# A change to a kernel

A Trainium2 kernel in raw Bass. Each change is traced through the code before it is run; then its result is given, and at the end why.

## The inputs

From the reference program:

~~~python
kernel_name = 'mk_gnn_preln_d4_gnn_r8_eb46f0'
~~~

The reference program's inputs, by name, type and shape:

~~~text
x: float32 [12500, 32]
src: int32 [400000]
dst: int32 [400000]
edge_attr_10: float32 [400000, 10]
edge_attr_3: float32 [400000, 3]
edge_attr_32: float32 [400000, 32]
edge_attr_4: float32 [400000, 4]
edge_attr_8: float32 [400000, 8]
edge_weight: float32 [400000]
L0_gnn_eps: float32 [1]
L1_gnn_W1: float32 [10, 16]
L1_gnn_W2: float32 [16, 896]
L3_gnn_fc_w1: float32 [8, 256]
L3_gnn_fc_w2: float32 [256, 256]
~~~

## The kernel

This version passes the check below. Parts that the changes do not touch are left out, as marked.

~~~python
from contextlib import ExitStack
import concourse.bass as bass
from concourse import mybir
F32 = mybir.dt.float32
BF16 = mybir.dt.bfloat16
I32 = mybir.dt.int32
ALU = mybir.AluOpType
ACT = mybir.ActivationFunctionType
AX = mybir.AxisListType
N, D, E = 12500, 32, 400000
P = 128
T = 5
GE = P * T
G = E // GE
NP, NJ = 125, N // 125
EJ = E // NP
UNROLL = 4
PEEL = G - (G - 2 * UNROLL + 3) // UNROLL * UNROLL
TRASH = P
WIN = 32
# ... lines 21 to 33 left out
EMB_ROWS = (EMB1 + EMB3) * T
SPLIT = 3
SUM1, MSG1 = 64, 96
EPS = 1e-5
TANH_GAIN = 1.593
class Group:
    def __init__(self, base, i=None):
        self.base, self.i = base, i
    def slot(self, n):
        return self.base % n
    def times(self, per, more=0):
        at = per * self.base + more
        return at if self.i is None else self.i * (per * UNROLL) + at
    def turn(self, n):
        at = self.base // n
        return at if self.i is None else self.i * (UNROLL // n) + at
def wait_count(eng, sem, count):
    if isinstance(count, int) and count <= 0:
        return
    eng.wait_ge(sem, count)
# ... lines 54 to 65 left out
class Sems:
    def __init__(self, nc, prefix):
        self.nc, self.prefix, self.made = nc, prefix, {}
# ... lines 69 to 78 left out
        sb = lambda name, shape, dt=F32: ctx.enter_context(nc.sbuf_tensor(name, shape, dt))
        zeros = sb("zeros", [P, 2 * D])
        vec = sb("vec", [NP, EJ * 3])
# ... lines 82 to 160 left out
        sb = lambda name, shape, dt=F32: ctx.enter_context(nc.sbuf_tensor(f"L{layer}_{name}", shape, dt))
# ... lines 162 to 246 left out
def edge_pass(nc, a, layer):
# ... lines 248 to 251 left out
    width = {"e32": 32, "unit": 3, "weight": 1, "e4": 4}
    emb = {1: EMB1, 3: EMB3}.get(layer)
# ... lines 254 to 257 left out
    with ExitStack() as ctx:
        sem = a["sems"][layer]
        sb = lambda name, shape, dt=F32: ctx.enter_context(nc.sbuf_tensor(f"g{layer}_{name}", shape, dt))
        ps = lambda name, shape, dt=F32: ctx.enter_context(nc.psum_tensor(f"g{layer}_{name}", shape, dt))
        idx = {n: [sb(f"i_{n}{s}", [P, T], I32) for s in range(UNROLL)] for n in ("src", "dst")}
# ... lines 263 to 266 left out
        msg = [sb(f"msg{s}", [P, T, D]) for s in range(2)] if layer != 2 else got["dst"]
# ... lines 268 to 270 left out
        earlier = sb("earlier", [P, T, P])
        idxf = sb("idxf", [P, T])
        repeat = sb("repeat", [P, T])
        before = sb("before", [P, P])
# ... lines 275 to 277 left out
        gathered = [sem(f"gathered{s}") for s in range(2)]
        scattered = [sem(f"scattered{s}") for s in range(2)]
        v, load_used, got_used, same_ready, slot_ready, msg_ready, sum_ready, summed_ready, const, const2, weights_in, weights_ready = (
# ... lines 281 to 293 left out
        if layer == 1:
            w1 = sb("w1", [EMB1, HID1])
            w2_in = sb("w2_in", [HID1, 7, MUL1, OUT1])
            w2 = sb("w2", [HID1, 1024])
            vec_w = sb("vec_w", [HID1, MUL1, OUT1])
            vec_w_ready = sem("vec_w_ready")
            ht = [sb(f"ht{s}", [HID1, GE]) for s in range(2)]
# ... lines 301 to 310 left out
            p_h = ps("p_h", [HID1, 1024])
            p_w = [ps(f"p_w{s}", [P, 1024]) for s in range(2)]
        if layer == 3:
            w1 = sb("w1", [EMB3, HID3])
            w2_in = sb("w2_in", [P, 2, 4, MUL3, MUL3])
            w2 = sb("w2", [P, 2, 256])
            ht = [sb(f"ht{s}", [P, 2, GE]) for s in range(2)]
# ... lines 318 to 320 left out
            prods = sb("prods", [P, T, 128])
# ... lines 322 to 326 left out
            p_h = [ps(f"p_h{k}", [P, 1024]) for k in range(2)]
            p_w = ps("p_w", [P, 3 * 512])
        if emb:
            h_mm, ht_ready, w_mm, w_used, red_ready, gate_ready = (
                sem(n) for n in ("h_mm", "ht_ready", "w_mm", "w_used", "red_ready", "gate_ready"))
# ... lines 332 to 358 left out
        def _(pool):
# ... lines 360 to 367 left out
            def gather(g):
# ... lines 369 to 373 left out
                for n in gathers:
                    for t in range(T):
# ... lines 376 to 378 left out
                        ).then_inc(gathered[s2], 16)
# ... lines 380 to 399 left out
            for s in range(2):
                pool.wait_ge(scattered[s], SCATTERED * ((G + 1 - s) // 2))
        @block.vector
        def _(dve):
# ... lines 404 to 430 left out
            def body(g):
# ... lines 432 to 457 left out
                dve.wait_ge(gathered[s2], g.turn(2) * GATHERED + GATHERED)
                if layer == 0:
                    link(vec.tensor_add(got["src"][s2][:], got["src"][s2][:], attr["e32"][s][:]))
                    vec.tensor_scalar_max(msg[s2][:], got["src"][s2][:], 0.0).then_inc(msg_ready, 1)
                    dve.wait_ge(msg_ready, g.times(1, 1))
# ... lines 463 to 466 left out
                if layer == 1:
# ... lines 468 to 474 left out
                    for t in range(T):
                        b = (g.base * T + t) % 2
                        dve.wait_ge(w_mm, g.times(T, t + 1))
                        vec.tensor_mul(prod[:, t, :].rearrange("p (o u) -> p o u", u=32), p_w[b][:, 0:768].rearrange("p (o u) -> p o u", u=32),
                                       spread(u32[:, t, :], [P, 24, 32], 1))
                        vec.tensor_tensor(prodv[:, t, :].rearrange("p (k w u) -> p k w u", w=8, u=16),
                                          spread(p_w[b][:, 768:896].rearrange("p (w u) -> p w u", u=16), [P, 3, 8, 16], 1),
                                          spread(v16[:, t, :, :].rearrange("p u k -> p k u"), [P, 3, 8, 16], 2), ALU.mult
                                          ).then_inc(w_used, 1)
                    dve.wait_ge(w_used, g.times(T, T))
                    vec.tensor_reduce(red[:], prod[:].rearrange("p t (o u) -> p t o u", u=32), AX.X, ALU.add).then_inc(red_ready, 1)
# ... lines 486 to 495 left out
                    vec.tensor_scalar_mul(msg[s2][:, :, 8:32], vout[:].rearrange("p t w k -> p t (w k)"), 0.25).then_inc(msg_ready, 1)
                    dve.wait_ge(msg_ready, g.times(1, 1))
                    vec.sem_inc(got_used)
                    vec.sem_inc(load_used)
                if layer == 3:
# ... lines 501 to 506 left out
                    dve.wait_ge(w_mm, g.times(1, 1))
                    pw = p_w[:, 0:1280].rearrange("p (t c) -> p t c", c=256)
# ... lines 509 to 516 left out
                    ins.then_inc(w_used, 1)
                    dve.wait_ge(w_used, g.times(1, 1))
# ... lines 519 to 524 left out
                    vec.tensor_add(msg[s2][:, :, 8:32].rearrange("p t (w k) -> p t w k", k=3), vout[:],
                                   rv[:].rearrange("p (t k) w -> p t w k", k=3)).then_inc(msg_ready, 1)
                    dve.wait_ge(msg_ready, g.times(1, 1))
# ... lines 528 to 535 left out
        def _(pe):
            def sum_repeats(g):
                s2 = g.slot(2)
                pe.wait_ge(same_ready, g.times(1, 1))
                if layer == 2:
                    pe.wait_ge(gathered[s2], g.turn(2) * GATHERED + GATHERED)
                else:
                    pe.wait_ge(msg_ready, g.times(1, 1))
# ... lines 544 to 551 left out
            def body(g):
                s, s2 = g.slot(UNROLL), g.slot(2)
                if layer == 1:
                    pe.wait_ge(loaded[s], g.turn(UNROLL) * LOADS + LOADS)
                    wait_count(pe, ht_ready, g.times(1))
# ... lines 557 to 559 left out
                    last.then_inc(h_mm, 1)
                    pe.wait_ge(ht_ready, g.times(1, 1))
                    for t in range(T):
# ... lines 563 to 565 left out
                        wait_count(pe, w_used, g.times(T, t - 1))
# ... lines 567 to 569 left out
                        last.then_inc(w_mm, 1)
                elif layer == 3:
                    pe.wait_ge(loaded[s], g.turn(UNROLL) * LOADS + LOADS)
                    wait_count(pe, ht_ready, g.times(1))
# ... lines 574 to 577 left out
                    last.then_inc(h_mm, 1)
                    if g.base >= 1:
                        sum_repeats(Group(g.base - 1, g.i))
                    pe.wait_ge(ht_ready, g.times(1, 1))
                    wait_count(pe, w_used, g.times(1))
# ... lines 583 to 586 left out
                    last.then_inc(w_mm, 1)
                else:
                    sum_repeats(g)
            if emb:
# ... lines 591 to 595 left out
            if emb:
                sum_repeats(Group(G - 1))
# ... lines 598 to 601 left out
        def _(act):
# ... lines 603 to 608 left out
            def body(g):
                s2 = g.slot(2)
                if layer == 1:
                    act.wait_ge(h_mm, g.times(1, 1))
                    wait_count(act, w_mm, g.times(T, -T))
                    nc.scalar.activation(ht[s2][:], p_h[:, 0:GE], ACT.Relu,
                                         scale=0.2 ** 0.5 / 4.0).then_inc(ht_ready, 1)
# ... lines 616 to 618 left out
                    wait_count(act, msg_ready, g.times(1, -1))
                    nc.scalar.activation(gate[s2][:], red[:, :, 0:16], ACT.Tanh, scale=1.0 / 32 ** 0.5).then_inc(gate_ready, 1)
                elif layer == 3:
                    act.wait_ge(h_mm, g.times(1, 1))
                    wait_count(act, w_mm, g.times(1, -1))
                    for k in range(2):
                        last = nc.scalar.activation(ht[s2][:, k, :], p_h[k][:, 0:GE], ACT.Relu,
                                                    scale=0.5 / 16.0 * (1.0 / 128.0) ** 0.5 / (E / N) ** 0.5)
                    last.then_inc(ht_ready, 1)
                    if g.base >= 1:
                        copy_sums(Group(g.base - 1, g.i))
                else:
                    copy_sums(g)
# ... lines 632 to 639 stand in the diff
    for step in range(WARM):
        body(plain(step))
    with eng.Fori(0, (G - WARM) // UNROLL) as i:
        for c in range(UNROLL):
            body(lambda k, c=c: Group(WARM + c - k, i))
    for step in range(G, G + DEPTH):
        body(plain(step))
assert (G - WARM) % UNROLL == 0 and WARM > DEPTH + UNROLL
def done(eng, sem, g):
    eng.wait_ge(sem, g.times(1, 1))
def free(eng, sem, g, slots):
    wait_count(eng, sem, g.times(1, 1 - slots))
# ... lines 652 to 656 left out
def window_setup(nc, a):
    with ExitStack() as ctx:
        sem = Sems(nc, "win")
        sb = lambda name, shape, dt=F32: ctx.enter_context(nc.sbuf_tensor(f"win_{name}", shape, dt))
        GP = G // NP
        dst = sb("dst", [NP, GP, GE], I32)
        row = sb("row", [NP, GP, GE], I32)
# ... lines 664 to 666 left out
        negrel = sb("negrel", [NP, GP, GE])
        rel_row = sb("rel_row", [NP, GP, GE], BF16)
        spans = sb("spans", [1, G])
# ... lines 670 to 690 left out
        def _(dve):
# ... lines 692 to 694 left out
            vec.tensor_reduce(low[:], dst[:], AX.X, ALU.min).then_inc(v, 1)
            vec.tensor_reduce(high[:], dst[:], AX.X, ALU.max).then_inc(v, 1)
# ... lines 697 to 699 left out
            vec.tensor_tensor(negrel[:], spread(low[:], [NP, GP, GE], 2), dst[:], ALU.subtract).then_inc(v, 1)
            vec.tensor_tensor(rel_row[:], row[:], spread(low[:], [NP, GP, GE], 2), ALU.subtract).then_inc(v, 1)
            dve.wait_ge(back, 32)
            vec.tensor_reduce(a["widest"][:], spans[:], AX.X, ALU.max).then_inc(widest_ready, 1)
    sem.clear()
def pair_setup(nc, a):
    CHUNKS, BLOCKS = 10, PAIRS // NP // 10
    PIECES = ((0, 2), (2, 4), (4, BLOCKS))
    GATHERED = 16 * BLOCKS
    with ExitStack() as ctx:
        sem = Sems(nc, "pair")
        sb, ps = tensors(nc, ctx, "pair")
# ... lines 712 to 788 left out
        def _(dve):
# ... lines 790 to 802 left out
            def search(c):
                dve.wait_ge(heads_in[c % 2], (c // 2 + 1) * GATHERED)
                link(vec.tensor_tensor(under[:], heads[c % 2][:], spread(node[:, blocks(c)], [NP, BLOCKS, HEADS], 2), ALU.is_lt))
                vec.tensor_reduce(place[:, blocks(c)], under[:], AX.X, ALU.add).then_inc(counted, 1)
# ... lines 807 to 811 left out
            def columns(c):
# ... lines 813 to 828 left out
                vec.scalar_tensor_tensor(row_f[s][:], inside[:], -float(OUTSIDE), row_f[s][:], ALU.mult, ALU.add).then_inc(split_ready, 1)
# ... lines 830 to 835 left out
            vec.tensor_reduce(total[:], count[:], AX.X, ALU.add).then_inc(total_ready, 1)
# ... lines 837 to 863 left out
def window_sums(nc, a, layer):
    with ExitStack() as ctx:
        sem = a["sems"][layer]
        PARTS, PJ = 4, NJ // 4
        p_all = ctx.enter_context(nc.psum_tensor(f"f{layer}_sums", [NP, NJ * D], F32)) if layer != 1 else None
# ... lines 869 to 874 left out
        rows = D if layer != 2 else 3 * D
        nodes = a["acc_t"][:, 0:N].rearrange("d (p j) -> d p j", j=NJ)
        @block.tensor
        def _(pe):
# ... lines 879 to 883 left out
            for c in range(PARTS):
                if c >= 2:
                    pe.wait_ge(taken, c - 1)
                for j in range(PJ):
                    bank, at = j // 7, j % 7 * 64
# ... lines 889 to 891 left out
            for c in range(PARTS):
                pe.wait_ge(taken, PARTS - 1 + c if c < 2 else PARTS + c - 1)
                for j in range(PJ):
                    bank, at = j // 16, j % 16 * D
# ... lines 896 to 899 left out
        def _(dve):
            vec = nc.vector
            if layer != 1:
                dve.wait_ge(turned, 1)
                vec.tensor_copy(a["sums_sb"][:], p_all[:]).then_inc(copied, 1)
# ... lines 905 to 908 left out
            for c in range(PARTS):
# ... lines 910 to 918 left out
                vec.tensor_reduce(mixed_sum[c % 2][:], mix[c % 2][:].rearrange("p j k (w u) -> p j k w u", u=8), AX.X, ALU.add).then_inc(mixed, 1)
                dve.wait_ge(mixed, c + 1)
                vec.tensor_copy(sums[:, c * PJ:(c + 1) * PJ, 8:D].rearrange("p j (w k) -> p j k w", k=3), mixed_sum[c % 2][:]).then_inc(copied, 1)
            for c in range(PARTS):
# ... lines 923 to 925 left out
                for bank in range(2):
                    j0, j1 = 16 * bank, min(16 * bank + 16, PJ)
                    own = p_part[:, c % 2, bank, 0:(j1 - j0) * D].rearrange("p (j d) -> p j d", d=D)
# ... lines 929 to 933 left out
def table_sums(nc, a, layer):
    with ExitStack() as ctx:
# ... lines 936 to 940 left out
        def _(sp):
            for t in range(T):
                sp.dma_start(parts[t][:], a["acc"][layer][t][0:N, :].rearrange("(p j) d -> p (j d)", p=NP)).then_inc(sums_in, 16)
# ... lines 944 to 949 left out
def clear_tables(nc, a, layer):
    with ExitStack() as ctx:
# ... lines 952 to 956 left out
        def _(pool):
            pool.memset(zeros[:], 0.0).then_inc(zeroed, 1)
        @block.sync
        def _(sp):
            sp.wait_ge(zeroed, 1)
            for rows in a["acc"][layer]:
                sp.dma_start(rows[0:N, :].rearrange("(p r) d -> p (r d)", p=NP), zeros[0:NP, :]).then_inc(zero_out, 16)
# ... lines 964 to 974 stand in the diff
        dist = self.dist[g.slot(2)]
        free(act, self.hot_ready, g, 2)
        for t in range(T):
# ... lines 978 to 999 stand in the diff
def window_pass_0(nc, a):
    LOADS, GATHERED = 16 * 3, 16 * T
    PIECES = ((0, 2), (2, 4), (4, 5))
# ... lines 1003 to 1009 stand in the diff
        rows = [sb(f"rows{s}", [P, T, D]) for s in range(UNROLL)]
        msg = [sb(f"msg{s}", [P, T, D]) for s in range(2)]
        pair = [sb(f"pair{s}", [P, PAIRS_G, 2]) for s in range(UNROLL)]
        hot_row = [sb(f"hot_row{s}", [P, PAIRS_G, P], BF16) for s in range(2)]
        hot_lo = [sb(f"hot_lo{s}", [P, PAIRS_G, SRC_LO], BF16) for s in range(2)]
        counts = [sb(f"counts{s}", [P, PAIRS_G, SRC_LO], BF16) for s in range(UNROLL)]
        emb = [sb(f"emb{s}", [EMB_ROWS, P]) for s in range(UNROLL)]
# ... lines 1017 to 1021 left out
        p_deg = ps("p_deg", [P, SRC_LO])
        p_count = ps("p_count", [P, 5, 512])
        p_iota = ps("p_iota", [P, P + SRC_LO])
        loaded = [sem(f"loaded{s}") for s in range(UNROLL)]
        idx_in = [sem(f"idx_in{s}") for s in range(UNROLL)]
        gathered = [sem(f"gathered{s}") for s in range(UNROLL)]
# ... lines 1028 to 1031 left out
        iota_ready, pair_hot_ready, count_mm, count_moved, added, msg_ready, zero_ready, deg_ready, deg_moved, deg_turned, deg_copied, deg_out = (
            sem(n) for n in ("iota_ready", "pair_hot_ready", "count_mm", "count_moved", "added", "msg_ready", "zero_ready",
# ... lines 1034 to 1036 left out
        def _(sp):
            def step(at):
                if g := at(0):
                    s, k = g.slot(UNROLL), g.times(1)
                    fetched(sp, gathered, g, GATHERED, UNROLL)
                    sp.nop(nofuse=True)
                    sp.dma_start(idx[s][:], pick(a["src"], k)).then_inc(idx_in[s], 16)
                    free(sp, msg_ready, g, UNROLL)
                    free(sp, w.hot_ready, g, UNROLL)
# ... lines 1046 to 1049 left out
                    sp.dma_start(emb[s][:], pick(a["emb_pack"], k)).then_inc(emb_in[s], 16)
# ... lines 1051 to 1060 left out
            for s in range(UNROLL):
                sp.wait_ge(stored[s], 32 * ((G + UNROLL - 1 - s) // UNROLL))
                sp.wait_ge(emb_out[s], 32 * ((G + UNROLL - 1 - s) // UNROLL))
# ... lines 1064 to 1076 left out
        def _(dve):
# ... lines 1078 to 1080 left out
            def step(at):
                if g := at(1):
# ... lines 1083 to 1087 left out
                    vec.tensor_copy(emb_parts[s][:, 0, :], emb[s][:]).then_inc(emb_high, 1)
# ... lines 1089 to 1092 left out
                    vec.tensor_sub(emb_rest[:], emb[s][:], emb_parts[s][:, 0, :]).then_inc(emb_left, 1)
# ... lines 1094 to 1098 left out
                    vec.tensor_add(rows[s][:], rows[s][:], edge[s][:]).then_inc(added, 1)
# ... lines 1100 to 1102 left out
                    vec.tensor_scalar_max(msg[s2][:], rows[s][:], 0.0).then_inc(msg_ready, 1)
# ... lines 1104 to 1111 left out
        def _(act):
            def step(at):
# ... lines 1114 to 1122 left out
                if g := at(2):
# ... lines 1124 to 1126 left out
                    for layer, rows in EMB.items():
                        act.dma_start(pick(a["emb_parts"][layer].rearrange("g s e n -> g s (e n)"), k).rearrange("s (r c) -> r s c", c=P),
                                      emb_parts[s][first:first + rows * T, :, :]).then_inc(emb_out[s], 16)
# ... lines 1130 to 1132 left out
        def _(pe):
# ... lines 1134 to 1150 left out
            pe.wait_ge(count_moved, len(PIECES) * G)
# ... lines 1152 to 1155 left out
def gather_tile(pool, table, idx, rows, t, sem):
    pool.indirect_dma_start(out=rows[:, t, :], out_offset=None, in_=table[0:N, :],
                            in_offset=bass.IndirectOffsetOnAxis(ap=idx[:, t:t + 1], axis=0)).then_inc(sem, 16)
def gather_rows(pool, table, idx, rows, sem):
    for t in range(T):
        gather_tile(pool, table, idx, rows, t, sem)
def load_weights_3(nc, w2_in, w2):
    vec = nc.vector
    for k in range(2):
# ... lines 1165 to 1168 left out
        vec.tensor_copy(w2[:, k, 128:192].rearrange("h (o u) -> h o u", u=8), r[2])
        last = vec.tensor_copy(w2[:, k, 192:256].rearrange("h (o u) -> h o u", u=8), r[3])
    return last
class StackedEmbedding:
    BLOCKS = ((0, 3, 0), (3, 2, 1), (5, 1, 2))
    def __init__(self, nc, a, layer, sb, columns, depth=None):
        self.nc, self.a, self.layer, sem = nc, a, layer, a["sems"][layer]
        self.rows, self.columns = EMB[layer], columns
        n = 6 * self.rows
        self.depth = depth or n
        self.emb = [sb(f"emb{s}", [self.depth, GE], BF16) for s in range(UNROLL)]
        self.whole, self.rest = sb("w1_whole", [n, columns]), sb("w1_rest", [n, columns])
        self.parts = sb("w1_parts", [n, SPLIT, columns], BF16)
        self.weights = sb("w1", [self.depth, columns], BF16)
        self.whole_in, self.split, self.placed, self.cleared = sem("w1_whole_in"), sem("w1_split"), sem("w1_placed"), sem("w1_cleared")
    def load(self, sp, g, sem):
        table = self.a["emb_parts"][self.layer]
        for first, parts, _ in self.BLOCKS:
            sp.dma_start(self.emb[g.slot(UNROLL)][first * self.rows:(first + parts) * self.rows, :],
                         table[bass.ds(g.times(1), 1), 0:parts, :, :].rearrange("g s e n -> (g s e) n")).then_inc(sem, 16)
    def load_weights(self, sp, source, shape):
        for block in range(6):
            to = self.whole[block * self.rows:(block + 1) * self.rows, :]
            sp.dma_start(to if shape is None else to.rearrange("k (u h) -> k u h", u=shape[1]), source).then_inc(self.whole_in, 16)
        sp.wait_ge(self.split, 4)
        sp.wait_ge(self.cleared, 1)
        for first, parts, part in self.BLOCKS:
            at = slice(first * self.rows, (first + parts) * self.rows)
            sp.dma_start(self.weights[at, :], self.parts[at, part, :]).then_inc(self.placed, 16)
    def split_weights(self, dve):
        vec, parts = self.nc.vector, self.parts
        for tile in self.emb:
            vec.memset(tile[:], 0.0)
        vec.memset(self.weights[:], 0.0).then_inc(self.cleared, 1)
        dve.wait_ge(self.whole_in, 6 * 16)
        vec.tensor_copy(parts[:, 0, :], self.whole[:]).then_inc(self.split, 1)
        dve.wait_ge(self.split, 1)
        vec.tensor_sub(self.rest[:], self.whole[:], parts[:, 0, :]).then_inc(self.split, 1)
        dve.wait_ge(self.split, 2)
        vec.tensor_copy(parts[:, 1, :], self.rest[:]).then_inc(self.split, 1)
        dve.wait_ge(self.split, 3)
        vec.tensor_sub(parts[:, 2, :], self.rest[:], parts[:, 1, :]).then_inc(self.split, 1)
    def ready(self, pe):
# ... lines 1212 to 1231 stand in the diff
        prods = sb("prods", [P, T, 128])
# ... lines 1233 to 1240 stand in the diff
        dots_ready, x_ready, w_used, red_ready, vout_ready, msg_ready, h_mm, ht_ready, w_mm, weights_in, weights_ready = (
            sem(n) for n in ("dots_ready", "x_ready", "w_used", "red_ready", "vout_ready", "msg_ready", "h_mm", "ht_ready",
                             "w_mm", "weights_in", "weights_ready"))
        block = ctx.enter_context(nc.Block())
        @block.sync
        def _(sp):
            sp.dma_start(w2_in[:], a["w2_3"]).then_inc(weights_in, 16)
            hidden.load_weights(sp, a["w1_3"], None)
            def step(at):
                if g := at(0):
                    s, k = g.slot(UNROLL), g.times(1)
                    fetched(sp, gathered, g, GATHERED, UNROLL)
                    sp.nop(nofuse=True)
# ... lines 1254 to 1260 stand in the diff
            pipeline(sp, step)
        @block.gpsimd
        def _(pool):
            def step(at):
                if g := at(0):
                    s = g.slot(UNROLL)
                    free(pool, msg_ready, g, UNROLL)
# ... lines 1268 to 1274 stand in the diff
            vec = nc.vector
            hidden.split_weights(dve)
            dve.wait_ge(weights_in, 16)
# ... lines 1278 to 1284 stand in the diff
                    free(dve, msg_ready, g, 1)
                    v8 = gs[:, :, 8:32].rearrange("p t (u k) -> p t u k", k=3)
                    vec.tensor_mul(dots[:], v8, spread(sh[:, :, 1:4], [P, T, 8, 3], 2)).then_inc(dots_ready, 1)
                    vec.tensor_mul(x16[:, :, 0:8], gs[:, :, 0:8], sh[:, :, 0:1].to_broadcast([P, T, 8]))
                    vec.tensor_mul(sv[:].rearrange("p t k u -> p t u k"), v8, sh[:, :, 0:1].unsqueeze(3).to_broadcast([P, T, 8, 3]))
                    done(dve, dots_ready, g)
# ... lines 1291 to 1297 stand in the diff
                        vec.tensor_mul(prodt[:, t0:t1, :].rearrange("p t (w u) -> p t w u", u=8),
                                       pw[:, :, 128:192].rearrange("p t (w u) -> p t w u", u=8), spread(gs[:, t0:t1, 0:8], [P, n, 8, 8], 2))
                        for t in range(t0, t1):
                            last = vec.tensor_mul(prodv[:, 3 * t:3 * t + 3, :].rearrange("p k (w u) -> p k w u", u=9)[:, :, :, 0:8],
                                                  spread(pw[:, t - t0, 192:256].rearrange("p (w u) -> p w u", u=8), [P, 3, 8, 8], 1),
# ... lines 1303 to 1332 stand in the diff
            pipeline(act, step)
        @block.tensor
        def _(pe):
            pe.wait_ge(weights_ready, 1)
            hidden.ready(pe)
            def step(at):
# ... lines 1339 to 1360 stand in the diff
        self.nc, self.a, self.layer, sem = nc, a, layer, a["sems"][layer]
        self.rel_row = [sb(f"rel_row{s}", [SPLIT * WIN, GE], BF16) for s in range(UNROLL)]
        self.nodes = [sb(f"nodes{s}", [SPLIT * WIN, D], BF16) for s in range(UNROLL)]
        self.hot = [sb(f"hot_t{s}", [SPLIT * WIN, GE], BF16) for s in range(2)]
        self.p_rows = ps("p_rows", [P, T, D])[:] if p_rows is None else p_rows
        self.hot_ready, self.rows_ready = sem("hot_t_ready"), sem("rows_ready")
    def load(self, sp, g, sem):
        s, k = g.slot(UNROLL), g.times(1)
        sp.nop(nofuse=True)
        base = sp.value_load(self.a["base_sb"][0:1, bass.ds(k, 1)], min_val=0, max_val=N - 1)
        sp.dma_start(self.rel_row[s][:], self.a["rel_row"][bass.ds(k, 1), :].to_broadcast([SPLIT * WIN, GE])).then_inc(sem, 16)
        for part in range(SPLIT):
            sp.dma_start(self.nodes[s][part * WIN:(part + 1) * WIN, :],
                         self.a["split"][self.layer][bass.ds(base, WIN), part * D:(part + 1) * D]).then_inc(sem, 16)
    def one_hot(self, dve, g):
        free(dve, self.rows_ready, g, 2)
        self.nc.vector.tensor_scalar(self.hot[g.slot(2)][:], self.rel_row[g.slot(UNROLL)][:], self.a["node_iota"][:, 0:1], None,
                                     ALU.is_equal).then_inc(self.hot_ready, 1)
    def product(self, pe, g):
        done(pe, self.hot_ready, g)
        nodes = self.nodes[g.slot(UNROLL)]
        for t in range(T):
            last = self.nc.tensor.matmul(self.p_rows[:, t, :], self.hot[g.slot(2)][:, t * P:(t + 1) * P], nodes[:],
                                         start=True, stop=True)
        last.then_inc(self.rows_ready, 1)
def window_pass_1(nc, a):
    LOADS_A, LOADS_B, GATHERED = 16 * 7, 16 * 3, 16 * T
    SGT, G_ROWS, T_AT, QUAD, WIDE = 24, 16, 16, 32, 64
    with ExitStack() as ctx:
        sem = a["sems"][1]
# ... lines 1391 to 1397 stand in the diff
        p_src = p_wv[:].rearrange("p (t s w u) -> p s t w u", s=2, w=8, u=8)[:, 0]
        p_dst = p_wv[:].rearrange("p (t s c) -> p s t c", s=2, c=64)[:, 1]
        p_sgt = ps("p_sgt", [P, 4 * P])
        p_he = ps("p_he", [P, 1024])
        p_xt = p_he[0:SPLIT * 32, :]
        p_xe = [ps(f"p_xe{s}", [P, 512]) for s in range(2)]
        idx = [sb(f"idx{s}", [P, T], I32) for s in range(UNROLL)]
        hidden = StackedEmbedding(nc, a, 1, sb, P, P)
# ... lines 1406 to 1408 left out
        rows = [sb(f"rows{s}", [P, T, D]) for s in range(UNROLL)]
# ... lines 1410 to 1414 left out
        xt = [sb(f"xt{s}", [P, GE], BF16) for s in range(2)]
        he = [sb(f"he{s}", [P, GE]) for s in range(UNROLL)]
# ... lines 1417 to 1420 left out
        sgt = [sb(f"sgt{s}", [P, GE]) for s in range(2)]
# ... lines 1422 to 1424 left out
        msg = [sb(f"msg{s}", [P, T, MSG1]) for s in range(2)]
# ... lines 1426 to 1437 left out
        gathered = [sem(f"gathered{s}") for s in range(UNROLL)]
        (he_mm, he_ready, src_copied, dst_copied, dots_ready, q_ready, high_ready, rest_ready, mid_ready, low_ready,
         xt_mm, xt_ready, xe_ready, prod_ready, sgt_tile, wv_ready, wv_used, redv_ready, vout_ready, sgt_first, sgt_last, out_ready,
         gate_ready, gate_copied, msg_ready, weights_in, vec_w_ready, vec_w2_ready, weights_ready, picks, bent_ready, cleared, wdst_ready) = (
# ... lines 1442 to 1448 left out
        def _(sp):
# ... lines 1450 to 1453 left out
            def step(at):
                if g := at(0):
# ... lines 1456 to 1458 left out
                    sp.dma_start(idx[s][:], pick(a["src"], k)).then_inc(idx_in[s], 16)
# ... lines 1460 to 1497 left out
                        gather_tile(pool, a["table"][1], idx[s], rows[s], t, gathered[s])
            pipeline(pool, step)
        @block.vector
        def _(dve):
# ... lines 1502 to 1544 left out
            def step(at):
# ... lines 1546 to 1550 left out
                if g := at(2):
                    done(dve, dots_ready, g)
                    free(dve, low_ready, g, 2)
                    vec.tensor_reduce(x32[g.slot(2)][:, :, 16:32], dots[g.slot(2)][:], AX.X, ALU.add).then_inc(q_ready, 1)
# ... lines 1555 to 1573 left out
                if g := at(4):
# ... lines 1575 to 1577 left out
                    vec.tensor_reduce(redv[:], prodv[:].rearrange("p t (o u) -> p t o u", u=9), AX.X, ALU.add).then_inc(redv_ready, 1)
# ... lines 1579 to 1592 left out
                if g := at(4):
                    s2 = g.slot(2)
                    done(dve, wdst_ready, g)
                    vec.tensor_mul(msg[s2][:, :, 0:SUM1].rearrange("p t (w u) -> p t w u", u=8), wdst[s2][:].rearrange("p t (w u) -> p t w u", u=8),
                                   spread(gate[s2][:, :, 8:16], [P, T, 8, 8], 3)).then_inc(msg_ready, 1)
# ... lines 1598 to 1604 left out
        def _(act):
            def activate(g, t0, t1):
                act.wait_ge(sgt_tile, g.times(T, t1))
                at, n = t0 % 4 * P, (t1 - t0) * P
                nc.scalar.copy(sgt[g.slot(2)][:, t0 * P:t1 * P], p_sgt[:, at:at + n]).then_inc(sgt_last if t1 == T else sgt_first, 1)
            def step(at):
# ... lines 1611 to 1617 left out
                if g := at(1):
# ... lines 1619 to 1623 left out
                    nc.scalar.copy(v16[s][:, :, 0:8, :].rearrange("p t u k -> p t (u k)"), rows[s][:, :, 8:32]).then_inc(src_copied, 1)
                if g := at(4):
# ... lines 1626 to 1628 left out
                    nc.scalar.activation(bent[s2][:], p_out[:, :, 0:G_ROWS], ACT.Tanh, scale=1.0 / 32 ** 0.5).then_inc(bent_ready, 1)
                    done(act, gate_ready, g)
                    free(act, w.acc_ready, g, 2)
                    nc.scalar.copy(msg[s2][:, :, SUM1:SUM1 + 8], gate[s2][:, :, 0:8]).then_inc(gate_copied, 1)
# ... lines 1633 to 1636 left out
                if g := at(1):
# ... lines 1638 to 1644 left out
                    nc.scalar.activation(he[s][:], p_he[:, 0:GE], ACT.Relu, scale=0.2 ** 0.5 / 4.0).then_inc(he_ready, 1)
# ... lines 1646 to 1652 left out
                if g := at(2):
                    done(act, xt_mm, g)
                    wait_count(act, xe_ready, g.times(T, -T))
                    nc.scalar.copy(xt[g.slot(2)][0:SPLIT * 32, :], p_xt[:, 0:GE]).then_inc(xt_ready, 1)
# ... lines 1657 to 1745 left out
def dense_pass_2(nc, a):
    QUARTERS, SLOTS, BANKS = 4, 8, 8
    HI_Q = SRC_HI // QUARTERS
    WIDTH = HI_Q * SRC_LO
    BANK = WIDTH // BANKS
    CHUNKS = (N + P - 1) // P
    with ExitStack() as ctx:
        sem = a["sems"][2]
        sb, ps = tensors(nc, ctx, "d2")
        nodes = sb("nodes", [P, CHUNKS, 3 * D], BF16)
        rows = [sb(f"rows{s}", [P, WIDTH], BF16) for s in range(SLOTS)]
# ... lines 1757 to 1837 left out
        for layer in range(4):
# ... lines 1839 to 1884 left out
~~~

## The check

Each version is built for the chip and then run in the instruction-level simulator with its race detector on. The run must end, and the outputs must be finite and agree with the reference within bounds. A version can fail by a data race, a semaphore race, a deadlock, NaN or inf, wrong values, a read of memory that it has not written, or a refusal by the build. The simulator fills memory that was never written with NaN and refuses most reads of bytes that still belong to an earlier tile.

## Change 1, to the kernel above

~~~diff
--- before.py
+++ after.py
@@ -632,8 +632,8 @@
             groups(act, body)
             if emb:
                 copy_sums(Group(G - 1))
-DEPTH = 4
-WARM = (G - DEPTH - UNROLL) % UNROLL + DEPTH + UNROLL
+DEPTH = 5
+WARM = (G - DEPTH - UNROLL - 1) % UNROLL + DEPTH + UNROLL + 1
 def pipeline(eng, body):
     def plain(step):
         return lambda k: Group(step - k) if 0 <= step - k < G else None
@@ -964,11 +964,12 @@
                 sp.dma_start(rows[N:N + TRASH, :], zeros[0:TRASH, 0:D]).then_inc(zero_out, 16)
             sp.wait_ge(zero_out, 32 * T)
 class WindowPass:
-    def __init__(self, nc, a, layer, sb, ps, p_acc=None, width=D):
+    def __init__(self, nc, a, layer, sb, p_accs, width=D, hots=2):
         self.nc, self.a, self.width, sem = nc, a, width, a["sems"][layer]
+        self.hots, self.accs = hots, len(p_accs)
         self.dist = [sb(f"dist{s}", [P, T, WIN]) for s in range(2)]
-        self.hot = [sb(f"hot{s}", [P, T, WIN]) for s in range(2)]
-        self.p_acc = ps("p_acc", [D, WIN])[:] if p_acc is None else p_acc
+        self.hot = [sb(f"hot{s}", [P, T, WIN]) for s in range(hots)]
+        self.p_accs = p_accs
         self.dist_ready, self.hot_ready, self.acc_ready, self.acc_added = (
             sem(n) for n in ("dist_ready", "hot_ready", "acc_ready", "acc_added"))
     def one_hot(self, act, g, negrel):
@@ -978,22 +979,23 @@
             last = self.nc.scalar.activation(dist[:, t, :], self.a["row_iota"][:, 0:WIN], ACT.Abs, bias=negrel[:, t:t + 1])
         last.then_inc(self.dist_ready, 1)
         done(act, self.dist_ready, g)
-        free(act, self.acc_ready, g, 2)
-        self.nc.scalar.activation(self.hot[g.slot(2)][:], dist[:], ACT.Relu, scale=-1.0, bias=1.0).then_inc(self.hot_ready, 1)
+        free(act, self.acc_ready, g, self.hots)
+        self.nc.scalar.activation(self.hot[g.slot(self.hots)][:], dist[:], ACT.Relu, scale=-1.0, bias=1.0).then_inc(self.hot_ready, 1)
     def sum_window(self, pe, g, msg, msg_ready):
         done(pe, self.hot_ready, g)
         done(pe, msg_ready, g)
-        free(pe, self.acc_added, g, 1)
+        free(pe, self.acc_added, g, self.accs)
         pe.nop(nofuse=True)
         for t in range(T):
-            last = self.nc.tensor.matmul(self.p_acc, msg[:, t, :], self.hot[g.slot(2)][:, t, :], start=t == 0, stop=t == T - 1)
+            last = self.nc.tensor.matmul(self.p_accs[g.slot(self.accs)], msg[:, t, :], self.hot[g.slot(self.hots)][:, t, :],
+                                         start=t == 0, stop=t == T - 1)
         last.then_inc(self.acc_ready, 1)
     def add_window(self, dve, g):
         base = dve.value_load(self.a["base_sb"][0:1, bass.ds(g.times(1), 1)], min_val=0, max_val=N - 1)
         done(dve, self.acc_ready, g)
         free(dve, self.acc_added, g, 1)
         nodes = self.a["acc_t"][0:self.width, bass.ds(base, WIN)]
-        self.nc.vector.tensor_add(nodes, nodes, self.p_acc).then_inc(self.acc_added, 1)
+        self.nc.vector.tensor_add(nodes, nodes, self.p_accs[g.slot(self.accs)]).then_inc(self.acc_added, 1)
 def tensors(nc, ctx, prefix):
     return (lambda name, shape, dt=F32: ctx.enter_context(nc.sbuf_tensor(f"{prefix}_{name}", shape, dt)),
             lambda name, shape, dt=F32: ctx.enter_context(nc.psum_tensor(f"{prefix}_{name}", shape, dt)))
@@ -1003,7 +1005,7 @@
     with ExitStack() as ctx:
         sem = a["sems"][0]
         sb, ps = tensors(nc, ctx, "w0")
-        w = WindowPass(nc, a, 0, sb, ps)
+        w = WindowPass(nc, a, 0, sb, [ps("p_acc", [D, WIN])[:]])
         idx = [sb(f"idx{s}", [P, T], I32) for s in range(UNROLL)]
         edge = [sb(f"edge{s}", [P, T, D]) for s in range(UNROLL)]
         negrel = [sb(f"negrel{s}", [P, T]) for s in range(UNROLL)]
@@ -1212,20 +1214,24 @@
         pe.wait_ge(self.placed, 3 * 16)
 def window_pass_3(nc, a):
     LOADS, GATHERED = 16 * 5, 16 * T
-    BANKS = ((0, 2), (2, 4), (4, T))
+    BANKS, WBANKS = ((0, 2), (2, 4), (4, T)), 4
     with ExitStack() as ctx:
         sem = a["sems"][3]
         sb, ps = tensors(nc, ctx, "w3")
-        w = WindowPass(nc, a, 3, sb, ps)
+        p_acc = ps("p_acc", [2 * D, WIN])
+        p_hb = [ps(f"p_h{b}", [P, 512]) for b in range(len(BANKS))]
+        p_h = [p_hb[b][:, 0:2 * P * (t1 - t0)].rearrange("p (k e) -> p k e", k=2) for b, (t0, t1) in enumerate(BANKS)]
+        p_w = [ps(f"p_w{s}", [P, 512]) for s in range(WBANKS)]
+        w = WindowPass(nc, a, 3, sb, [p_acc[D * s:D * (s + 1), :] for s in range(2)], hots=UNROLL)
         idx = [sb(f"idx{s}", [P, T], I32) for s in range(UNROLL)]
         harm = [sb(f"harm{s}", [P, T, 4]) for s in range(UNROLL)]
         hidden = StackedEmbedding(nc, a, 3, sb, HID3)
         negrel = [sb(f"negrel{s}", [P, T]) for s in range(UNROLL)]
         rows = [sb(f"rows{s}", [P, T, D]) for s in range(UNROLL)]
-        msg = [sb(f"msg{s}", [P, T, D]) for s in range(2)]
+        msg = [sb(f"msg{s}", [P, T, D]) for s in range(UNROLL)]
         w2_in = sb("w2_in", [P, 2, 4, MUL3, MUL3])
         w2 = sb("w2", [P, 2, 256])
-        ht = [sb(f"ht{s}", [P, 2, GE]) for s in range(2)]
+        ht = [sb(f"ht{s}", [P, 2, GE]) for s in range(UNROLL)]
         x16 = sb("x16", [P, T, 16])
         sv = sb("sv", [P, T, 3, MUL3])
         dots = sb("dots", [P, T, MUL3, 3])
@@ -1233,8 +1239,6 @@
         prodt = sb("prodt", [P, T, 64])
         prodv = sb("prodv", [P, T * 3, 8 * 9])
         rt = sb("rt", [P, T, 8])
-        p_h = [ps(f"p_h{k}", [P, 1024]) for k in range(2)]
-        p_w = ps("p_w", [P, 3 * 512])
         loaded = [sem(f"loaded{s}") for s in range(UNROLL)]
         idx_in = [sem(f"idx_in{s}") for s in range(UNROLL)]
         gathered = [sem(f"gathered{s}") for s in range(UNROLL)]
@@ -1254,7 +1258,6 @@
                     sp.dma_start(idx[s][:], pick(a["src"], k)).then_inc(idx_in[s], 16)
                     free(sp, msg_ready, g, UNROLL)
                     free(sp, w.hot_ready, g, UNROLL)
-                    free(sp, h_mm, g, UNROLL)
                     sp.dma_start(harm[s][:].rearrange("p t d -> p (t d)"), pick(a["e4"], k)).then_inc(loaded[s], 16)
                     hidden.load(sp, g, loaded[s])
                     sp.dma_start(negrel[s][:], pick(a["negrel"], k)).then_inc(loaded[s], 16)
@@ -1268,7 +1271,16 @@
                     pool.nop(nofuse=True)
                     arrived(pool, idx_in, g, 16)
                     pool.nop(nofuse=True)
-                    gather_rows(pool, a["table"][3], idx[s], rows[s], gathered[s])
+                    wait_count(pool, msg_ready, g.times(1, -2))
+                    pool.nop(nofuse=True)
+                    gather_tile(pool, a["table"][3], idx[s], rows[s], 0, gathered[s])
+                    wait_count(pool, x_ready, g.times(1, -1))
+                    pool.nop(nofuse=True)
+                    gather_tile(pool, a["table"][3], idx[s], rows[s], 1, gathered[s])
+                    for b in range(len(BANKS)):
+                        wait_count(pool, w_used, g.times(len(BANKS), b + 1 - 2 * len(BANKS)))
+                        pool.nop(nofuse=True)
+                        gather_tile(pool, a["table"][3], idx[s], rows[s], 2 + b, gathered[s])
             pipeline(pool, step)
         @block.vector
         def _(dve):
@@ -1278,7 +1290,7 @@
             load_weights_3(nc, w2_in, w2).then_inc(weights_ready, 1)
             def step(at):
                 if g := at(2):
-                    s2 = g.slot(2)
+                    sm = g.slot(UNROLL)
                     gs, sh = rows[g.slot(UNROLL)], harm[g.slot(UNROLL)]
                     arrived(dve, loaded, g, LOADS)
                     arrived(dve, gathered, g, GATHERED)
@@ -1291,7 +1303,7 @@
                     vec.tensor_reduce(x16[:, :, 8:16], dots[:], AX.X, ALU.add).then_inc(x_ready, 1)
                     done(dve, x_ready, g)
                     for b, (t0, t1) in enumerate(BANKS):
-                        n, pw = t1 - t0, p_w[:, t0 * 256:t1 * 256].rearrange("p (t c) -> p t c", c=256)
+                        n, pw = t1 - t0, p_w[(g.base * len(BANKS) + b) % WBANKS][:, 0:(t1 - t0) * 256].rearrange("p (t c) -> p t c", c=256)
                         dve.wait_ge(w_mm, g.times(len(BANKS), b + 1))
                         vec.tensor_mul(prods[:, t0:t1, :].rearrange("p t (w u) -> p t w u", u=16),
                                        pw[:, :, 0:128].rearrange("p t (w u) -> p t w u", u=16), spread(x16[:, t0:t1, :], [P, n, 8, 16], 2))
@@ -1303,30 +1315,28 @@
                                                   spread(sv[:, t, :, :], [P, 3, 8, 8], 2))
                         last.then_inc(w_used, 1)
                     dve.wait_ge(w_used, g.times(len(BANKS), len(BANKS)))
-                    free(dve, w.acc_ready, g, 2)
+                    free(dve, w.acc_ready, g, UNROLL)
                     vec.tensor_reduce(rt[:], prodt[:].rearrange("p t (w u) -> p t w u", u=8), AX.X, ALU.add).then_inc(red_ready, 1)
-                    vec.tensor_reduce(msg[s2][:, :, 0:8], prods[:].rearrange("p t (w u) -> p t w u", u=16), AX.X, ALU.add)
+                    vec.tensor_reduce(msg[sm][:, :, 0:8], prods[:].rearrange("p t (w u) -> p t w u", u=16), AX.X, ALU.add)
                     done(dve, red_ready, g)
                     vec.tensor_mul(prodv[:].rearrange("p (t k) (w u) -> p t w k u", k=3, u=9)[:, :, :, :, 8], spread(rt[:], [P, T, 8, 3], 3),
                                    spread(sh[:, :, 1:4], [P, T, 8, 3], 2)).then_inc(vout_ready, 1)
-                if g := at(3):
+                if g := at(5):
                     w.add_window(dve, g)
                 if g := at(2):
                     done(dve, vout_ready, g)
-                    vec.tensor_reduce(msg[g.slot(2)][:, :, 8:32].rearrange("p t (w k) -> p t k w", k=3),
+                    vec.tensor_reduce(msg[g.slot(UNROLL)][:, :, 8:32].rearrange("p t (w k) -> p t k w", k=3),
                                       prodv[:].rearrange("p (t k) (w u) -> p t k w u", k=3, u=9), AX.X, ALU.add).then_inc(msg_ready, 1)
             pipeline(dve, step)
         @block.scalar
         def _(act):
             def step(at):
                 if g := at(1):
-                    s2 = g.slot(2)
-                    done(act, h_mm, g)
-                    wait_count(act, w_mm, g.times(len(BANKS), -len(BANKS)))
-                    for k in range(2):
-                        last = nc.scalar.activation(ht[s2][:, k, :], p_h[k][:, 0:GE], ACT.Relu,
-                                                    scale=0.5 / 16.0 * (1.0 / 128.0) ** 0.5 / (E / N) ** 0.5)
-                    last.then_inc(ht_ready, 1)
+                    wait_count(act, w_mm, g.times(len(BANKS), len(BANKS) * (1 - UNROLL)))
+                    for b, (t0, t1) in enumerate(BANKS):
+                        act.wait_ge(h_mm, g.times(len(BANKS), b + 1))
+                        nc.scalar.activation(ht[g.slot(UNROLL)][:, :, t0 * P:t1 * P], p_h[b], ACT.Relu,
+                                             scale=0.5 / 16.0 * (1.0 / 128.0) ** 0.5 / (E / N) ** 0.5).then_inc(ht_ready, 1)
                 if g := at(2):
                     arrived(act, loaded, g, LOADS)
                     w.one_hot(act, g, negrel[g.slot(UNROLL)])
@@ -1339,22 +1349,23 @@
                 if g := at(1):
                     s = g.slot(UNROLL)
                     arrived(pe, loaded, g, LOADS)
-                    free(pe, ht_ready, g, 1)
-                    for k in range(2):
-                        for c0, c1 in ((0, 512), (512, GE)):
-                            last = nc.tensor.matmul(p_h[k][:, c0:c1], hidden.weights[:, k * P:(k + 1) * P], hidden.emb[s][:, c0:c1], start=True, stop=True)
-                    last.then_inc(h_mm, 1)
+                    for b, (t0, t1) in enumerate(BANKS):
+                        wait_count(pe, ht_ready, g.times(len(BANKS), b + 1 - len(BANKS)))
+                        for k in range(2):
+                            last = nc.tensor.matmul(p_h[b][:, k, :], hidden.weights[:, k * P:(k + 1) * P], hidden.emb[s][:, t0 * P:t1 * P],
+                                                    start=True, stop=True)
+                        last.then_inc(h_mm, 1)
                 if g := at(2):
-                    done(pe, ht_ready, g)
                     for bank, (t0, t1) in enumerate(BANKS):
-                        wait_count(pe, w_used, g.times(len(BANKS), bank + 1 - len(BANKS)))
+                        pe.wait_ge(ht_ready, g.times(len(BANKS), bank + 1))
+                        wait_count(pe, w_used, g.times(len(BANKS), bank + 1 - WBANKS))
                         for t in range(t0, t1):
                             for k in range(2):
-                                last = nc.tensor.matmul(p_w[:, t * 256:(t + 1) * 256], ht[g.slot(2)][:, k, t * P:(t + 1) * P], w2[:, k, :],
+                                last = nc.tensor.matmul(p_w[(g.base * len(BANKS) + bank) % WBANKS][:, (t - t0) * 256:(t - t0 + 1) * 256], ht[g.slot(UNROLL)][:, k, t * P:(t + 1) * P], w2[:, k, :],
                                                         start=k == 0, stop=k == 1)
                         last.then_inc(w_mm, 1)
-                if g := at(3):
-                    w.sum_window(pe, g, msg[g.slot(2)], msg_ready)
+                if g := at(4):
+                    w.sum_window(pe, g, msg[g.slot(UNROLL)], msg_ready)
             pipeline(pe, step)
 class WindowGather:
     def __init__(self, nc, a, layer, sb, ps, p_rows=None):
@@ -1391,7 +1402,7 @@
         sb, ps = tensors(nc, ctx, "w1")
         p_low = ps("p_low", [P, 512])
         p_rows = p_low[:, 0:T * D].rearrange("p (t d) -> p t d", d=D)
-        w = WindowPass(nc, a, 1, sb, ps, p_low[0:MSG1, T * D:T * D + WIN], MSG1)
+        w = WindowPass(nc, a, 1, sb, [p_low[0:MSG1, T * D:T * D + WIN]], MSG1)
         p_out = p_low[:, T * D + WIN:T * (D + WIDE) + WIN].rearrange("p (t o) -> p t o", o=WIDE)
         wg = WindowGather(nc, a, 1, sb, ps, p_rows)
         p_wv = ps("p_wv", [P, T * P])
~~~

### Trace

1. Hunks, in order.
 - DEPTH goes from 4 to 5, with a new WARM.
 - WindowPass takes `p_accs` and `hots`, so slots and waits follow `self.accs` and `self.hots`.
 - window_pass_0 passes one accumulator.
 - window_pass_3 gets a `p_acc` of [64, 32] split in two, three `p_hb` banks, four `p_w` banks, and `msg`, `ht` and `hot` four deep.
 - SP loses `free(sp, h_mm, g, UNROLL)`.
 - Pool issues the five gathers singly, behind waits on msg_ready, x_ready and w_used.
 - DVE rotates p_w, uses four msg slots, and adds the window at(5).
 - ACT makes ht per bank, so ht_ready counts 3 per group.
 - PE makes h_mm per bank, also 3 per group, and sums at(4).
 - window_pass_1 passes a list of one accumulator.

2. Pipeline arithmetic. G = 400000 / 640 = 625. WARM = (625 - 10) % 4 + 10 = 13. The assert needs (625 - 13) % 4 = 612 % 4 = 0 and 13 > 9, and both hold. The loop makes 153 trips, with last step 13 + 608 + 3 = 624. The tail runs steps 625 to 629, and at(5) of step 629 is group 624. In the loop the smallest base is 13 - 5 = 8, so no group is negative. The other passes have no at(5) among their printed lines and only gain an empty tail step.

3. Do slots stay constant inside the loop? `slot` uses base alone, and i adds multiples of 4. Slots of 4, 2 and 1 are therefore exact. For p_w, `(g.base * len(BANKS) + b) % WBANKS` omits 12·i, which is 0 mod 4. Group 13 bank 0 is item 39, slot 3; group 17 is item 51, slot 3.

4. PSUM space and shape. `p_acc` takes one bank, `p_hb` three and `p_w` four, which makes 8. The old layout was 1 + 2·2 + 3 = 8, again with the small tensor first. Its matmuls of 512 fp32 already needed bank alignment after that small tensor. Two-tile p_h views are 2·128·2 = 512 fp32, the last is 256, and each matmul writes 256 or 128 columns. Every output stays within a bank.

5. p_h reuse. PE waits `wait_count(pe, ht_ready, g.times(len(BANKS), b + 1 - len(BANKS)))`. For g=0 the counts are -2, -1, 0 and are skipped. For g=1 they are 1, 2, 3, the ACT reads of group 0 on those same banks. ACT waits h_mm ≥ 3g+b+1. At g=624, bank 2, PE needs 1872 and ACT needs 1875. PE writes and ACT reads of one bank alternate. The two k matmuls both start afresh and never accumulate, so the second clearing of the bank's bits loses nothing.

6. ht reuse. ACT waits `g.times(len(BANKS), len(BANKS) * (1 - UNROLL))`: at g=4 that is 12 - 9 = 3, so group 0's three w_mm are finished before slot 0 is rewritten. PE waits ht_ready ≥ 3g+bank+1 before reading `ht[...][:, k, t*P:(t+1)*P]`, whose columns that bank's activation wrote through `t0 * P:t1 * P`. All five tiles and both k are covered.

7. p_w reuse. PE waits w_used ≥ 3g+bank+1-4. Item 4 (g=1, bank 1) needs 1, and item 0 shared slot 0. DVE waits w_mm ≥ 3g+b+1 and takes the same slot formula. Its last read, in the `prodv` loop, carries the w_used increment behind the earlier reads on an in-order engine. Each reuse has its exact predecessor.

8. Could the removed h_mm wait on SP expose `hidden.emb[s]`? SP loading group 4 still runs `free(sp, msg_ready, g, UNROLL)`, msg_ready ≥ 1. DVE's message 0 follows its wait for w_mm ≥ 3; those PE products follow ht_ready 3, which follows h_mm 3, completed when all emb reads of group 0 were complete. The order is transitive through semaphores, and `harm` has the same guard. `negrel` keeps its hot_ready guard.

9. Gathers and slots. The leading `free(pool, msg_ready, g, UNROLL)` protects rows slot g%4. The new waits are stricter: tile 0 needs group g-3's message, tile 1 needs x_ready of g-2, and tiles 2 to 4 need w_used of g-2, bank b. At g=2: skipped, 1, then 1, 2, 3. At g=624: 622, 623, then 1867, 1868, 1869. Can this loop on itself? DVE working on g-2 needs gathers and loads of g-2; PE before w_mm(g-2) needs loads of g-1. Neither printed chain needs gathers of g. `fetched` has its body left out; its printed arguments name the gathered slot and UNROLL. The five `gather_tile` calls still give 80 per group, and readers wait for the whole 80.

10. Is there a cycle through PE, ACT and DVE? At step S, PE does h(S-1), w(S-2), sum(S-4). sum(S-4) needs msg S-4 from DVE step S-2 and, through `free(pe, self.acc_added, g, 2)`, the add of S-6 at DVE step S-1. DVE at step S adds S-5, which PE summed at step S-1. DVE's message S-2 needs acc_ready of S-6 from PE step S-2, and its w_mm from PE step S, issued before that step's sum. ACT's hot for S-2 also needs only sum S-6. Every edge points to an earlier point in the pipeline.

11. msg and hot reuse. Message group 4 waits acc_ready ≥ 1, and hot slot 0 waits for the same with `self.hots` = 4. PE reads both at slot g%4. `dist` keeps two slots with `free(act, self.hot_ready, g, 2)`. No reader is overtaken.

12. The two accumulators. Slices are partitions 0–31 and 32–63 of one bank. While DVE adds group g from one, PE may write g+1 in the other. Is this a bank collision? The Trainium skill's PSUM page reports different 32-partition quadrants of one bank as running clean, and places zero regions per bank × quadrant, so `start=t == 0` in one leaves the other's bits alone. Same-slot reuse waits acc_added ≥ g-1, hence group g-2's read.

13. Operand legality there. M = 32 and output partition 32 select column tile 32, an aligned position that the TensorE page allows. DVE's tensor_add has one PSUM input and one SBUF input. The page's mismatched-quadrant restriction concerns two SBUF inputs, so it does not reach this instruction. Successive adds to acc_t stay ordered by `free(dve, self.acc_added, g, 1)`.

14. SBUF grows by 1280 (msg) + 10240 (ht) + 1280 (hot) = 12800 bytes per partition. The total cannot be formed with globals left out; printed pass-3 tiles are modest next to 208 KiB.

15. Weighing. Counts, slots and tail agree, and no cycle appears. The riskiest new access is PE writing the second accumulator while DVE reads the first in one bank. The quadrant split and `free(pe, self.acc_added, g, self.accs)` close it, leaving only a possible stricter view of banks or output partitions. The forecast is a pass.

Verdict before the run: it passes the check (chance of passing: 84 in 100).

### Result

The version passed the check. It also gave the right result on a Trainium2 chip.

## Why change 1 passed

A near version failed with a data race:

~~~text
PsumBankConflict: PSUM bank conflict (core 0): DVE READ(w3_p_all) and the earlier PE WRITE(w3_p_all) both use PSUM bank 5, partitions 0-31, and nothing orders them: the earlier instruction is PE instruction #61170 and engine DVE is only synchronized with PE instructions through #61162.
Prior Instruction I-20683 :  PE Matmult out=[dt.float32@w3_p_all_set+2816:[[4096, 128], [1, 256]]] in=[dt.float32@w3_w2_set+256:[[512, 128], [1, 256]], dt.float32@w3_ht1_set+640:[[1280, 128], [1, 128]]] start_tensor_calc=False stop_tensor_calc=True tile_size=(128, 128) tile_position=(0, 0) 
[cut]
~~~

From that version to this one (the hunks that bear on the fault; one other is left out):

~~~diff
--- before.py
+++ after.py
@@ -1215,12 +1215,13 @@
 def window_pass_3(nc, a):
     LOADS, GATHERED = 16 * 5, 16 * T
-    BANKS = ((0, 2), (2, 4), (4, T))
+    BANKS, WBANKS = ((0, 2), (2, 4), (4, T)), 4
     with ExitStack() as ctx:
         sem = a["sems"][3]
         sb, ps = tensors(nc, ctx, "w3")
-        p_all = ps("p_all", [P, 8 * 512])
-        p_h = [p_all[:, 2 * P * t0:2 * P * t1].rearrange("p (k e) -> p k e", k=2) for t0, t1 in BANKS]
-        p_w = [p_all[:, (6 + T * s) * 256:(6 + T * s + T) * 256] for s in range(2)]
-        w = WindowPass(nc, a, 3, sb, [p_all[0:D, T * 256 + WIN * s:T * 256 + WIN * (s + 1)] for s in range(2)], hots=UNROLL)
+        p_acc = ps("p_acc", [2 * D, WIN])
+        p_hb = [ps(f"p_h{b}", [P, 512]) for b in range(len(BANKS))]
+        p_h = [p_hb[b][:, 0:2 * P * (t1 - t0)].rearrange("p (k e) -> p k e", k=2) for b, (t0, t1) in enumerate(BANKS)]
+        p_w = [ps(f"p_w{s}", [P, 512]) for s in range(WBANKS)]
+        w = WindowPass(nc, a, 3, sb, [p_acc[D * s:D * (s + 1), :] for s in range(2)], hots=UNROLL)
         idx = [sb(f"idx{s}", [P, T], I32) for s in range(UNROLL)]
         harm = [sb(f"harm{s}", [P, T, 4]) for s in range(UNROLL)]
@@ -1304,5 +1304,5 @@
                     done(dve, x_ready, g)
                     for b, (t0, t1) in enumerate(BANKS):
-                        n, pw = t1 - t0, p_w[g.slot(2)][:, t0 * 256:t1 * 256].rearrange("p (t c) -> p t c", c=256)
+                        n, pw = t1 - t0, p_w[(g.base * len(BANKS) + b) % WBANKS][:, 0:(t1 - t0) * 256].rearrange("p (t c) -> p t c", c=256)
                         dve.wait_ge(w_mm, g.times(len(BANKS), b + 1))
                         vec.tensor_mul(prods[:, t0:t1, :].rearrange("p t (w u) -> p t w u", u=16),
@@ -1359,8 +1359,8 @@
                     for bank, (t0, t1) in enumerate(BANKS):
                         pe.wait_ge(ht_ready, g.times(len(BANKS), bank + 1))
-                        wait_count(pe, w_used, g.times(len(BANKS), bank + 1 - 2 * len(BANKS)))
+                        wait_count(pe, w_used, g.times(len(BANKS), bank + 1 - WBANKS))
                         for t in range(t0, t1):
                             for k in range(2):
-                                last = nc.tensor.matmul(p_w[g.slot(2)][:, t * 256:(t + 1) * 256], ht[g.slot(UNROLL)][:, k, t * P:(t + 1) * P], w2[:, k, :],
+                                last = nc.tensor.matmul(p_w[(g.base * len(BANKS) + bank) % WBANKS][:, (t - t0) * 256:(t - t0 + 1) * 256], ht[g.slot(UNROLL)][:, k, t * P:(t + 1) * P], w2[:, k, :],
                                                         start=k == 0, stop=k == 1)
                         last.then_inc(w_mm, 1)
~~~

The easiest break was the p_w rotation, where PE writes ahead of DVE's reads. The rule, from the message and the PSUM page alike, is that PE and DVE may not touch one bank and 32-partition quadrant unordered, even in different columns.

The near version cut both p_w buffers from one `p_all`, at `(6 + T * s) * 256`: columns 1536–2815 and 2816–4095. A bank is 512 fp32, so bank 5 (2560–3071) held tile 4 of buffer 0 and tile 0 of buffer 1. The message's PE output at +2816, with `ht1` at +640 (k=1, t=0), is the write of tile 0 in buffer 1. The DVE read is likely tile 4 of the preceding group in buffer 0; the message does not print its operand. The wait `bank + 1 - 2 * len(BANKS)` protected only the same columns two groups earlier, so nothing ordered this pair.

Here each `p_w{s}` is a [P, 512] tensor, one bank in size, used by one item at a time. Item n takes slot n % 4, and PE waits for `w_used` of item n-4 through `bank + 1 - WBANKS`, so every bank reuse has its exact DVE read ahead of it. The accumulators, which share a bank, lie in different quadrants (partitions 0–31 and 32–63).

The trace in hindsight. The forecast was right. Step 7 decided it, with step 4: each p_w slot is a bank of its own, and the wait names its previous reader. Step 2 is false where it says the other passes "only gain an empty tail step": WARM also moves from 9, (625 - 8) % 4 + 8, to 13, so four steps leave the loop and its trips fall from 154 to 153. Step 4 inferred the bank alignment after the small `p_acc` from the earlier layout, since the allocator is not printed, and step 9 took `fetched` by its arguments alone. The pass, on the simulator and on the chip, settles for this version the doubts of step 15 about a stricter view of banks or of output partitions.

To carry over. When PSUM buffers are re-cut or rotated, convert each slot's column range to 512-fp32 banks and check that any two slots sharing a bank and quadrant are ordered between PE and the reader, since a wait for the same columns does not cover a neighbour in the bank.
